# Opening loads split unevenly: a smaller first transfer, first-block operands and opening products taken in three row pieces

A Trainium2 kernel in raw Bass, reviewed for correctness before it was run.

## The reference

~~~python
import numpy as np
import jax
import jax.numpy as jnp
def _softmax(x, axis=-1):
    return jax.nn.softmax(x, axis=axis)
def _gelu(x):
    return jax.nn.gelu(x, approximate=True)
def _silu(x):
    return jax.nn.silu(x)
def _sigmoid(x):
    return jax.nn.sigmoid(x)
def _layernorm(x, axis=-1, eps=1e-05):
    m = jnp.mean(x, axis=axis, keepdims=True)
    v = jnp.var(x, axis=axis, keepdims=True)
    return (x - m) / jnp.sqrt(v + eps)
def _scatter_add(tgt, idx, src, axis=0):
    return tgt.at[idx].add(src)
def _segment_sum(src, seg, n):
    return jax.ops.segment_sum(src, seg, n)
kernel_name = 'mk_cond_resid_d1_seqx_r2_7f8ea8'
def setup_inputs(seed: int=0):
    np.random.seed(seed)
    _w = jnp.asarray
    def _rec_inputs():
        import jax
        import jax.numpy as jnp
        _rk = jax.random.key(seed)
        x = -5.722e-05 + 0.9998 * jax.random.normal(jax.random.fold_in(_rk, 1), (2, 2048, 512), jnp.float32)
        _lenS = 2048 - jax.random.randint(jax.random.fold_in(_rk, 7), (2,), 0, max(1, 2048 // 4) + 1, jnp.int32)
        _lenS2 = 2048 - jax.random.randint(jax.random.fold_in(_rk, 8), (2,), 0, max(1, 2048 // 4) + 1, jnp.int32)
        cond_1024 = -0.0142567 + 1.00875 * jax.random.normal(jax.random.fold_in(_rk, 11), (2, 512), jnp.float32)
        return (x, cond_1024)
    x, cond_1024 = _rec_inputs()
    def _L0_cond_setup():
        import jax, jax.numpy as jnp
        import numpy as np
        MODEL_DIM = 512
        NUM_HEADS = 16
        HEAD_DIM = MODEL_DIM // NUM_HEADS
        BATCH = 16
        KEY_LEN = 2048
        key = jax.random.key(seed)
        ks = jax.random.split(key, 10)
        u = lambda k, shape: jax.random.uniform(k, shape, jnp.float32, -0.5, 0.5)
        return {'hidden_states': jax.random.normal(ks[0], (BATCH, 1, MODEL_DIM), jnp.float32), 'key_value_states': jax.random.normal(ks[1], (BATCH, KEY_LEN, MODEL_DIM), jnp.float32), 'Wq': u(ks[2], (MODEL_DIM, MODEL_DIM)), 'bq': u(ks[3], (MODEL_DIM,)), 'Wk': u(ks[4], (MODEL_DIM, MODEL_DIM)), 'bk': u(ks[5], (MODEL_DIM,)), 'Wv': u(ks[6], (MODEL_DIM, MODEL_DIM)), 'bv': u(ks[7], (MODEL_DIM,)), 'Wo': u(ks[8], (MODEL_DIM, MODEL_DIM)), 'bo': u(ks[9], (MODEL_DIM,))}
    _L0_cond_all = _L0_cond_setup()
    _L0_cond_in = {k: v for k, v in _L0_cond_all.items() if k in ('Wq', 'bq', 'Wk', 'bk', 'Wv', 'bv', 'Wo', 'bo')}
    del _L0_cond_all
    return {'x': x, 'cond_1024': cond_1024, 'L0_cond_Wq': _L0_cond_in['Wq'], 'L0_cond_bq': _L0_cond_in['bq'], 'L0_cond_Wk': _L0_cond_in['Wk'], 'L0_cond_bk': _L0_cond_in['bk'], 'L0_cond_Wv': _L0_cond_in['Wv'], 'L0_cond_bv': _L0_cond_in['bv'], 'L0_cond_Wo': _L0_cond_in['Wo'], 'L0_cond_bo': _L0_cond_in['bo']}
def reference(x, cond_1024, L0_cond_Wq, L0_cond_bq, L0_cond_Wk, L0_cond_bk, L0_cond_Wv, L0_cond_bv, L0_cond_Wo, L0_cond_bo):
    import jax
    import jax.numpy as jnp
    def _L0_cond_ref(hidden_states, key_value_states, Wq, bq, Wk, bk, Wv, bv, Wo, bo):
        import jax, jax.numpy as jnp
        import numpy as np
        MODEL_DIM = 512
        NUM_HEADS = 16
        HEAD_DIM = MODEL_DIM // NUM_HEADS
        BATCH = 16
        KEY_LEN = 2048
        B, K = (key_value_states.shape[0], key_value_states.shape[1])
        H, Dh = (NUM_HEADS, HEAD_DIM)
        q = hidden_states @ Wq.T + bq
        k = key_value_states @ Wk.T + bk
        v = key_value_states @ Wv.T + bv
        q = q.reshape(B, 1, H, Dh).transpose(0, 2, 1, 3)
        k = k.reshape(B, K, H, Dh).transpose(0, 2, 1, 3)
        v = v.reshape(B, K, H, Dh).transpose(0, 2, 1, 3)
        q = q / jnp.sqrt(jnp.asarray(Dh, q.dtype))
        scores = jnp.einsum('bhqd,bhkd->bhqk', q, k)[:, :, 0, :]
        attn = jnp.clip(scores, 0.0, 1.0)
        context = attn[..., None] * v
        context = context.transpose(0, 2, 1, 3).reshape(B, K, H * Dh)
        output = context @ Wo.T + bo
        return output
    x = x + _L0_cond_ref(cond_1024[:, None, :], x, L0_cond_Wq, L0_cond_bq, L0_cond_Wk, L0_cond_bk, L0_cond_Wv, L0_cond_bv, L0_cond_Wo, L0_cond_bo)
    return x
_drawn_inputs = setup_inputs
def setup_inputs(seed=0):
    import zlib
    import numpy as np
    out = dict(_drawn_inputs(seed))
    spreads = {}
    factors = {'L0_cond_bo': 5.945}
    for name, (base, spread) in spreads.items():
        noise = np.random.default_rng([zlib.crc32(name.encode()), seed]).standard_normal(out[name].shape)
        drawn = base * np.exp(spread * noise) if base else spread * noise
        out[name] = jnp.asarray(drawn.astype(out[name].dtype))
    for name, factor in factors.items():
        out[name] = (out[name] * factor).astype(out[name].dtype)
    return out
~~~

## The kernel before

This version passed the check below.

Parts that the change does not touch are left out, as marked.

~~~python
from contextlib import ExitStack
import numpy as np
import concourse.bass as bass
from concourse import mybir
P = 128
BATCH = 2
LEN = 2048
D = 512
HEADS = 16
HEAD_DIM = D // HEADS
KT = D // P
MT = D // P
NT = D // P
ROWS = 512
SUPERS = 4
HALF = 2 * ROWS
WBLOCK = 2 * 256
WARM_UP = 9
SCALE = float(HEAD_DIM) ** -0.5
SIDE = P // 2
COPIES = SIDE // HEADS
C_SAME = 0
C_HEAD = C_SAME + P
C_ONE = C_HEAD + HEADS
C_COND = C_ONE + 2 * BATCH * HEADS
C_COLS = C_COND + KT * BATCH
C_ALL = C_COLS + 4 * MT
F32 = mybir.dt.float32
F32R = mybir.dt.float32r
ALU = mybir.AluOpType
ACT = mybir.ActivationFunctionType
B11, B21, T2, T1, T3, T4, B22 = range(7)
W11, W12, S2, S1, S3, W22, S4 = range(7)
W21 = S3
Q11, Q12, Q21, Q22 = range(4)
FIRST_PHASE_KINDS = (B11, B21, T3, B22)
VALUES, OUTPUTS = "values", "outputs"
PHASES = ((VALUES, 0), (VALUES, 1), (OUTPUTS, 0), (VALUES, 2), (OUTPUTS, 1), (VALUES, 3), (OUTPUTS, 2), (OUTPUTS, 3))
LAST = len(PHASES) - 1
VALUES_AT = [PHASES.index((VALUES, s)) for s in range(SUPERS)]
OUTPUTS_AT = [PHASES.index((OUTPUTS, s)) for s in range(SUPERS)]
LAST_PIECES = ((0, 0, ROWS), (1, 0, ROWS // 2), (1, ROWS // 2, ROWS // 2))
def made(kind, phase):
    return phase + (kind in FIRST_PHASE_KINDS)
def build(nc, first_t, w21_t, x_t, wv_t, wo_t, wq_t, wk_t, constants, out_t):
    with ExitStack() as ctx:
        def sb(name, shape, dtype=F32):
            return ctx.enter_context(nc.sbuf_tensor(name, shape, dtype))
        def sem(name):
            return ctx.enter_context(nc.semaphore(name))
        x_raw = sb("x_raw", [P, 4, HALF])
        x_sum = sb("x_sum", [P, HALF])
        work = [sb(f"work{n}", [P, 4, HALF]) for n in range(3)]
        form_hi = sb("form_hi", [P, 7, 2, ROWS], F32R)
        form_lo = sb("form_lo", [P, 7, 2, ROWS], F32R)
        wv_hi = sb("wv_hi", [P, 7, 2, 256], F32R)
        wv_lo = sb("wv_lo", [P, 7, 2, 256], F32R)
        wo_hi = sb("wo_hi", [P, 7, 2, 256], F32R)
# ... lines 59 to 65 left out
        q_sum = sb("q_sum", [P, MT, BATCH])
        q_heads = sb("q_heads", [P, MT, BATCH * HEADS])
        a_full = sb("a_full", [P, 6, BATCH * HEADS])
        bk_q = sb("bk_q", [P, MT, BATCH])
        c_score = sb("c_score", [P, BATCH])
        cond = const[:, C_COND:C_COND + KT * BATCH].rearrange("p (k b) -> p k b", k=KT)
        bq, bk, bv, bo = (const[:, C_COLS + n * MT:C_COLS + (n + 1) * MT] for n in range(4))
        warm = nc.const_aps.tensor(1.0, [P, ROWS], dtype=mybir.dt.bfloat16)
        cond_home, q_home = (of[:, S4, :, :].rearrange("p t n -> p (t n)") for of in (wo_hi, wo_lo))
        cond_parts = cond_home.rearrange("p (k n) -> p k n", k=KT)
        q_parts = q_home.rearrange("p (m n) -> p m n", m=MT)
        q_rows, a_rows = relu[:, 0, :], relu[:, 1, :]
        first_x = [work[1][:, k, 0:ROWS] for k in range(2)]
        w11_raw = work[1][:, 0:2, ROWS:ROWS + 256]
        w21_raw = x_sum[:, 0:WBLOCK].rearrange("p (k n) -> p k n", k=2)
        second_w = {form: x_raw[:, Q11, n * WBLOCK:(n + 1) * WBLOCK].rearrange("p (k n) -> p k n", k=2)
                    for n, form in enumerate((W12, W22))}
        wv_raw = {W11: w11_raw, W21: w21_raw, **second_w}
        wv_sums = work[1][:, 2:4, :]
        wo_raw, wo_sums = work[2][:, 0:2, :], work[2][:, 2:4, :]
        def wblock(raw, n):
            return raw.rearrange("p t (b n) -> p (t b) n", n=WBLOCK)[:, n, :]
        def wq_raw(k):
            return work[0][:, (Q12, Q22)[k // 2], k % 2 * ROWS:(k % 2 + 1) * ROWS]
        def wk_raw(m):
            return wblock(wo_sums, m)
        def qk_tile(of, k):
            return of[:, (T1, T2)[k // 2], k % 2, :]
        banks = [ctx.enter_context(nc.psum_tensor(name, [P, 2, ROWS], F32)) for name in ("bank_x", "bank_y", "bank_z")]
        score_bank = [ctx.enter_context(nc.psum_tensor(f"score_bank{h}", [P, ROWS], F32)) for h in range(2)]
# ... lines 96 to 101 left out
        def side(phase):
            return banks[1 - phase % 2]
        last_bank = banks[2]
        def last_piece(piece):
            j, row, width = LAST_PIECES[piece]
            return score_bank[0][:, 0:width] if piece == 2 else last_bank[:, j, row:row + width]
        first_loaded = [sem(f"first_loaded{n}") for n in range(2)]
        w21_loaded, wv_loaded = sem("w21_loaded"), sem("wv_loaded")
        wo_loaded = sem("wo_loaded")
        small_loaded = sem("small_loaded")
        wq_loaded = [sem(f"wq_loaded{h}") for h in range(2)]
        wk_loaded = [sem(f"wk_loaded{h}") for h in range(2)]
        x_loaded = [sem(f"x_loaded{q}") for q in range(4)]
        first_half_hi, first_half_lo = sem("first_half_hi"), sem("first_half_lo")
        x_t1_ready, x_t2_ready = sem("x_t1_ready"), sem("x_t2_ready")
        x_t3_ready, x_t4_ready = sem("x_t3_ready"), sem("x_t4_ready")
        residual_added = [sem(f"residual_added{q}") for q in range(4)]
        stored = [sem(f"stored{q}") for q in range(4)]
        wv_sum_ready = [sem(f"wv_sum_ready{n}") for n in range(4)]
        wo_sum_ready = [sem(f"wo_sum_ready{n}") for n in range(4)]
        wv_hi_ready = [sem(f"wv_hi_ready{form}") for form in range(7)]
        wv_lo_ready = [sem(f"wv_lo_ready{form}") for form in range(7)]
        wo_hi_ready = [sem(f"wo_hi_ready{form}") for form in range(7)]
        wo_lo_ready = [sem(f"wo_lo_ready{form}") for form in range(7)]
        wk_hi_ready, wk_lo_ready = sem("wk_hi_ready"), sem("wk_lo_ready")
        wq_hi_ready, wq_lo_ready = sem("wq_hi_ready"), sem("wq_lo_ready")
# ... lines 128 to 149 left out
        out21_ready = sem("out21_ready")
        def wait(eng, semaphore, count):
            if count > 0:
                eng.wait_ge(semaphore, count)
        def context_set(s):
            return work[s % 2]
# ... lines 156 to 178 left out
        def _(sp):
            def load_x(s, q):
                sp.dma_start(x_raw[:, q, :], x_t[s, q]).then_inc(x_loaded[q], 16)
            def reload_x(s, kind, q):
                before = VALUES_AT[s - 1]
                sp.wait_ge(hi_ready[kind], made(kind, before))
                sp.wait_ge(lo_ready[kind], made(kind, before))
                load_x(s, q)
            def next_x(s):
                if s > 1:
                    sp.wait_ge(lo_ready[T4], made(T4, VALUES_AT[s - 1]))
                else:
                    for n in (0, 2):
                        sp.wait_ge(wv_sum_ready[n], 1)
                    for form in second_w:
                        sp.wait_ge(wv_lo_ready[form], 1)
                reload_x(s, B11, Q11)
                reload_x(s, T3, Q12)
                reload_x(s, B22, Q22)
                reload_x(s, B21, Q21)
            def swap_scores(s, half):
                sp.wait_ge(score_copied, score_number(s, half) + 1)
                wait(sp, scores_summed, score_number(s, half) - 1)
                for to, of in ((0, SIDE), (SIDE, 0)):
                    sp.dma_start(score_others[to:to + SIDE, half, :],
                                 score_rows[of:of + SIDE, half, :]).then_inc(scores_swapped[half], 16)
            def store(s, q):
                sp.wait_ge(residual_added[q], 16 * (s + 1))
                sp.dma_start(out_t[s, q], output_set(s)[:, q, :]).then_inc(stored[q], 16)
            for k in range(2):
                sp.dma_start(work[1][:, k, 0:ROWS + 256], first_t[k]).then_inc(first_loaded[k], 16)
            sp.dma_start(x_sum[:, 0:WBLOCK], w21_t).then_inc(w21_loaded, 16)
            sp.dma_start(x_raw[:, Q11, :], wv_t).then_inc(wv_loaded, 16)
            load_x(0, Q21)
            sp.dma_start(const[:, :], constants).then_inc(small_loaded, 16)
            for h in range(2):
                sp.dma_start(work[0][:, (Q12, Q22)[h], :], wq_t[:, h, :]).then_inc(wq_loaded[h], 16)
            load_x(0, Q12)
            load_x(0, Q22)
            for h in range(2):
                sp.dma_start(wo_sums[:, h, :], wk_t[:, h, :]).then_inc(wk_loaded[h], 16)
            sp.dma_start(wo_raw.rearrange("p t n -> p (t n)"), wo_t.rearrange("p b n -> p (b n)")).then_inc(wo_loaded, 16)
            next_x(1)
            swap_scores(0, 0)
# ... lines 223 to 234 left out
            store(1, Q22)
            sp.wait_ge(hi_ready[T3], made(T3, VALUES_AT[3]))
            sp.wait_ge(lo_ready[T3], made(T3, VALUES_AT[3]))
            sp.dma_start(x_raw[:, Q12, :], x_t[3, Q12]).then_inc(x_loaded[Q12], 16)
            store(1, Q21)
            swap_scores(3, 0)
# ... lines 241 to 246 left out
            for q, ready, count in ((Q11, out11_added, LAST), (Q22, out22_added, LAST + 1)):
                sp.wait_ge(ready, count)
                sp.dma_start(out_t[3, q], output_set(3)[:, q, :]).then_inc(stored[q], 16)
            for j in range(2):
                sp.wait_ge(out21_ready, j + 1)
                sp.dma_start(out_t[3, Q21, :, j * ROWS:(j + 1) * ROWS],
                             output_set(3)[:, Q21, j * ROWS:(j + 1) * ROWS]).then_inc(stored[Q21], 16)
            for piece, (j, row, width) in enumerate(LAST_PIECES):
                at = slice(j * ROWS + row, j * ROWS + row + width)
                sp.wait_ge(out12_added, LAST + piece)
                sp.dma_start(out_t[3, Q12, :, at], output_set(3)[:, Q12, at]).then_inc(stored[Q12], 16)
            for q, count in ((Q11, SUPERS), (Q22, SUPERS), (Q21, SUPERS + 1), (Q12, SUPERS - 1 + len(LAST_PIECES))):
                sp.wait_ge(stored[q], 16 * count)
        @block.tensor
        def _(pe):
            def operand_ready(kind, phase):
                pe.wait_ge(hi_ready[kind], made(kind, phase))
                pe.wait_ge(lo_ready[kind], made(kind, phase))
            def product(phase, kind, form, bank, grows=False):
                what, s = PHASES[phase]
                operand_ready(kind, phase)
                w_hi, w_lo = (wv_hi, wv_lo) if what == VALUES else (wo_hi, wo_lo)
                if what == VALUES and phase == 1:
                    pe.wait_ge(wv_hi_ready[form], wv_count(form))
                    pe.wait_ge(wv_lo_ready[form], wv_count(form))
                if what == OUTPUTS and s == 0:
                    pe.wait_ge(wo_hi_ready[form], 1)
# ... lines 274 to 312 left out
            def scores(s, half):
# ... lines 314 to 326 left out
                return mm
            def first_product(bank, form, kind, first, last, between=None):
                terms = [(wv_hi, form_hi), (wv_hi, form_lo), (wv_lo, form_hi)]
                if kind == B21:
                    terms = [terms[0], terms[2], terms[1]]
                for w, y in terms:
                    pe.wait_ge((wv_lo_ready if w is wv_lo else wv_hi_ready)[form], 2 if form == W11 else 1)
                    pe.wait_ge((lo_ready if y is form_lo else hi_ready)[kind], 1)
                    for k in range(2):
                        for j in range(2):
                            mm = pe.matmul(bank[:, j, :], w[:, form, k, j * P:(j + 1) * P], y[:, kind, k, :],
                                           start=first and w is terms[0][0] and y is terms[0][1] and k == 0,
                                           stop=last and w is terms[2][0] and y is terms[2][1] and k == 1)
                            if last and w is terms[2][0] and y is terms[2][1] and k == 1:
                                mm.then_inc(first_done, 1)
                    if between and w is terms[0][0] and y is terms[0][1]:
                        between()
                return mm
            def opening_products():
                for bank, form in ((banks[0], W11), (banks[1], W21)):
                    for k in range(2):
                        for w, y in ((wv_hi, form_hi), (wv_lo, form_hi), (wv_hi, form_lo)):
                            pe.wait_ge((wv_lo_ready if w is wv_lo else wv_hi_ready)[form], k + 1 if form == W11 else 1)
                            if k == 0:
                                pe.wait_ge(first_half_lo if y is form_lo else first_half_hi, 1)
                            else:
                                pe.wait_ge((lo_ready if y is form_lo else hi_ready)[B11], 1)
                            for j in range(2):
                                pe.matmul(bank[:, j, :], w[:, form, k, j * P:(j + 1) * P], y[:, B11, k, :],
                                          start=k == 0 and w is wv_hi and y is form_hi, stop=False)
            def rows(out, vectors, hi_semaphore, lo_semaphore):
                pe.wait_ge(hi_semaphore, KT)
                for k in range(KT):
                    pe.matmul(out[:, :], vectors[:, k, :], qk_tile(form_hi, k), start=k == 0, stop=False)
                pe.wait_ge(lo_semaphore, KT)
                for k in range(KT):
                    mm = pe.matmul(out[:, :], vectors[:, k, :], qk_tile(form_lo, k), start=False, stop=k == KT - 1)
                return mm
            def last_pieces(kind, form, grows):
                operand_ready(kind, LAST)
                for piece, (j, row, width) in enumerate(LAST_PIECES):
                    at = slice(j * P, (j + 1) * P)
# ... lines 369 to 393 left out
            pe.wait_ge(first_out[Q11], 2)
            first_product(banks[0], W21, T3, True, False, between=score_weight_rows).then_inc(w21_done, 1)
            pe.wait_ge(q_ready, 2)
            pe.matmul(c_psum, const[:, C_SAME:C_SAME + P], bk_q[:, :, :], start=True, stop=True)
# ... lines 398 to 441 left out
        def _(act):
            def hi(kind, phase):
                what, s = PHASES[phase]
                if what == VALUES:
                    semaphore, count = {
                        B11: (x_loaded[Q11], loads(Q11, s)), B21: (x_loaded[Q21], loads(Q21, s)),
                        B22: (x_loaded[Q22], loads(Q22, s)),
                        T1: (x_t1_ready, s), T2: (x_t2_ready, s), T3: (x_t3_ready, s), T4: (x_t4_ready, s)}[kind]
                    act.wait_ge(semaphore, count)
                else:
                    semaphore = {B11: context_ready[Q11], B21: context_ready[Q21], B22: context_ready[Q22],
                                 T1: c_t1_ready, T2: c_t2_ready, T3: c_t3_ready, T4: c_t4_ready}[kind]
                    act.wait_ge(semaphore, s + 1)
                before, s_before = PHASES[phase - 1]
                if phase == 1 and kind in (T1, T2):
# ... lines 457 to 459 left out
                else:
                    wait(act, done[kind], 2 * (phase - 1))
                nc.scalar.copy(flat(form_hi, kind), raw(kind, phase)).then_inc(hi_ready[kind], 1)
            def home_free(phase, q):
                what, s = PHASES[phase]
                if what == VALUES and s == 1:
                    for ready in wv_sum_ready:
                        act.wait_ge(ready, 1)
                    if q in (Q11, Q12):
                        act.wait_ge(lo_ready[B11], 1)
                    for form, count in {Q11: ((W11, 2),), Q12: ((W11, 2),), Q21: ((S1, 1), (S2, 1)),
                                        Q22: ((S4, 1), (S3, wv_count(S3)))}[q]:
                        act.wait_ge(wv_lo_ready[form], count)
                elif (what == VALUES and s > 1) or (what == OUTPUTS and s == 3):
                    old = OUTPUTS_AT[s - 2] if what == VALUES else OUTPUTS_AT[2]
                    for kind in {Q11: (T4,), Q12: (T3,), Q21: (B21, T4), Q22: (B22, T2, T3)}[q]:
                        act.wait_ge(lo_ready[kind], made(kind, old))
                elif s == 0:
                    for ready in wo_sum_ready:
                        act.wait_ge(ready, 1)
                    for form in {Q11: (W11, W12), Q12: (W22,), Q21: (S1, S2), Q22: (S3, S4)}[q]:
                        act.wait_ge(wo_lo_ready[form], 1)
                else:
                    act.wait_ge(stored[q], 16 * s)
            def copy_out(phase, q, of, scale, semaphore, done_semaphore, done_count):
                what, s = PHASES[phase]
                bias = bv if what == VALUES else bo
                home_free(phase, q)
                for j in range(2):
                    act.wait_ge(done_semaphore, done_count + j + 1)
                    tile = 2 * (q in (Q21, Q22)) + j
                    nc.scalar.activation(result_set(phase)[:, q, j * ROWS:(j + 1) * ROWS], of[:, j, :], ACT.Identity,
                                         bias=bias[:, tile:tile + 1], scale=scale).then_inc(semaphore, 1)
            def copy_b11(phase):
                copy_out(phase, Q11, grown(phase), 1.0, b11_copied, done[B11], 2 * (phase - 1))
# ... lines 495 to 500 left out
            def copy_scores(s, half):
                act.wait_ge(score_done, score_number(s, half) + 1)
                wait(act, relu_ready, score_number(s, half) - 1)
                nc.scalar.copy(score_rows[:, half, :], score_bank[half][:, :]).then_inc(score_copied, 1)
            def relu_scores(s, half):
                act.wait_ge(scores_summed, score_number(s, half) + 1)
# ... lines 507 to 513 left out
            def first_hi(kind, q):
                act.wait_ge(x_loaded[q], 16)
                nc.scalar.copy(flat(form_hi, kind), x_raw[:, q, :]).then_inc(hi_ready[kind], 1)
            def w21_part():
                act.wait_ge(w21_loaded, 16)
                nc.scalar.copy(wv_hi[:, W21, :, :], w21_raw).then_inc(wv_hi_ready[W21], 1)
            def wv_part(form):
                act.wait_ge(wv_loaded, 16)
                nc.scalar.copy(wv_hi[:, form, :, :], second_w[form]).then_inc(wv_hi_ready[form], 1)
            def wv_sum_part(form, n):
                act.wait_ge(wv_sum_ready[n], 1)
                if form == S3:
                    act.wait_ge(w21_done, 1)
                nc.scalar.copy(flat(wv_hi, form), wblock(wv_sums, n)).then_inc(wv_hi_ready[form], 1)
            def first_values(q, bank, count):
                act.wait_ge(small_loaded, 16)
                if q in (Q12, Q22):
                    act.wait_ge(wq_lo_ready, KT)
                for j in range(2):
                    act.wait_ge(first_done, count + j + 1)
                    tile = 2 * (q in (Q21, Q22)) + j
                    nc.scalar.activation(context_set(0)[:, q, j * ROWS:(j + 1) * ROWS], bank[:, j, :], ACT.Identity,
                                         bias=bv[:, tile:tile + 1], scale=1.0).then_inc(first_out[q], 1)
            def first_half(k, semaphore):
                act.wait_ge(first_loaded[k], 16)
                nc.scalar.copy(form_hi[:, B11, k, :], first_x[k]).then_inc(semaphore, 1)
            def wq_part(k):
                act.wait_ge(wq_loaded[k // 2], 16)
                nc.scalar.copy(qk_tile(form_hi, k), wq_raw(k)).then_inc(wq_hi_ready, 1)
            def copy_q_rows():
                act.wait_ge(q_rows_done, 1)
                nc.scalar.copy(q_rows, q_rows_psum[:, :]).then_inc(q_rows_ready, 1)
            def copy_a_rows():
                act.wait_ge(a_rows_done, 1)
                nc.scalar.copy(a_rows, a_rows_psum[:, :]).then_inc(a_rows_ready, 1)
            def wk_part(m):
                act.wait_ge(wk_loaded[m // 2], 16)
                act.wait_ge(q_rows_done, 1)
                nc.scalar.copy(qk_tile(form_hi, m), wk_raw(m)).then_inc(wk_hi_ready, 1)
            def wo_part(form, n):
                act.wait_ge(wo_loaded, 16)
                nc.scalar.copy(flat(wo_hi, form), wblock(wo_raw, n)).then_inc(wo_hi_ready[form], 1)
            def wo_sum_part(form, n):
                act.wait_ge(wo_sum_ready[n], 1)
                if form == S4:
                    act.wait_ge(q_rows_done, 1)
                nc.scalar.copy(flat(wo_hi, form), wblock(wo_sums, n)).then_inc(wo_hi_ready[form], 1)
            first_half(0, first_half_hi)
            first_half(1, hi_ready[B11])
            w21_part()
            wv_part(W12)
            wv_part(W22)
            first_hi(B21, Q21)
            wv_sum_part(S1, 0)
            wq_part(0)
            wq_part(1)
            wv_sum_part(S2, 1)
            wq_part(2)
            wq_part(3)
            first_hi(T3, Q12)
            wv_sum_part(S4, 2)
# ... lines 575 to 686 left out
        def _(pool):
            def add_residual(s, q, semaphore, count):
                pool.wait_ge(semaphore, count)
                pool.dma_start(output_set(s)[:, q, :], x_t[s, q], accum_op=ALU.add).then_inc(residual_added[q], 16)
            nc.gpsimd.memset(cond_home.bitcast(F32), 0.0).then_inc(zeros_ready, 1)
            nc.gpsimd.memset(q_home.bitcast(F32), 0.0).then_inc(zeros_ready, 1)
# ... lines 693 to 701 left out
        def _(dve):
            def lo_part(to, of, hi):
                return nc.vector.tensor_tensor(to, of, hi.bitcast(F32), ALU.subtract)
            def lo(kind, phase):
                dve.wait_ge(hi_ready[kind], made(kind, phase))
                lo_part(flat(form_lo, kind), raw(kind, phase), flat(form_hi, kind)).then_inc(lo_ready[kind], 1)
            def sum_scores(s, half):
                dve.wait_ge(scores_swapped[half], 32 * (s + 1))
                nc.vector.tensor_tensor(score_rows[:, half, :], score_rows[:, half, :], score_others[:, half, :],
                                        ALU.add).then_inc(scores_summed, 1)
            def context(s, q):
                half = q in (Q12, Q22)
                phase = VALUES_AT[s]
                semaphore, count = {Q11: (out11_added, phase), Q21: (out21_copied, 2 * phase),
                                    Q12: (out12_added, phase), Q22: (out22_added, phase)}[q]
                if s == 0:
                    semaphore, count = first_out[q], 2
                dve.wait_ge(semaphore, count)
                dve.wait_ge(relu_ready, score_number(s, half) + 1)
                nc.vector.scalar_tensor_tensor(
                    out=pair(context_set(s), q), in0=relu[:, half:half + 1, :].to_broadcast([P, 2, ROWS]), scalar=1.0,
                    in1=pair(context_set(s), q), op0=ALU.min, op1=ALU.mult).then_inc(context_ready[q], 1)
            def add_out(phase, q, bank, kind, copied, semaphore):
                dve.wait_ge(done[kind], 2 * phase)
                dve.wait_ge(copied, 2 * phase)
                if phase == LAST:
                    dve.wait_ge(x_added[q], 1)
                to = pair(result_set(phase), q)
                nc.vector.tensor_tensor(to, bank[:, :, :], to, ALU.add).then_inc(semaphore, 1)
            def add_out11(phase):
                add_out(phase, Q11, side(phase), B21, b11_copied, out11_added)
# ... lines 733 to 736 left out
            def context_t1(phase):
                s = PHASES[phase][1]
                dve.wait_ge(hi_ready[B11], made(B11, phase))
                dve.wait_ge(context_ready[Q11], s + 1)
                dve.wait_ge(context_ready[Q12], s + 1)
# ... lines 742 to 749 left out
            def context_t2(phase):
                s = PHASES[phase][1]
                dve.wait_ge(hi_ready[T1], made(T1, phase))
                dve.wait_ge(c_t1_ready, s + 1)
                dve.wait_ge(context_ready[Q22], s + 1)
                blocks = context_set(s)
                nc.vector.tensor_tensor(blocks[:, Q11, :], blocks[:, Q11, :], blocks[:, Q22, :], ALU.add).then_inc(c_t2_ready, 1)
            def context_t4(phase):
                s = PHASES[phase][1]
                dve.wait_ge(hi_ready[T2], made(T2, phase))
                dve.wait_ge(c_t2_ready, s + 1)
                dve.wait_ge(context_ready[Q21], s + 1)
                blocks = context_set(s)
                nc.vector.tensor_tensor(blocks[:, Q11, :], blocks[:, Q11, :], blocks[:, Q21, :], ALU.add).then_inc(c_t4_ready, 1)
            def x_t1(phase):
# ... lines 765 to 767 left out
                if s == 1:
                    dve.wait_ge(wv_lo_ready[W21], 1)
                    dve.wait_ge(wv_sum_ready[0], 1)
                    dve.wait_ge(wv_sum_ready[3], 1)
# ... lines 772 to 777 left out
            def x_t2(phase):
                s = PHASES[phase][1]
                dve.wait_ge(hi_ready[T1], made(T1, phase))
                dve.wait_ge(x_t1_ready, s)
                dve.wait_ge(x_loaded[Q22], loads(Q22, s))
                nc.vector.tensor_tensor(x_sum[:, :], x_sum[:, :], x_raw[:, Q22, :], ALU.add).then_inc(x_t2_ready, 1)
            def x_t4(phase):
                s = PHASES[phase][1]
                dve.wait_ge(hi_ready[T2], made(T2, phase))
                dve.wait_ge(x_t2_ready, s)
                dve.wait_ge(x_loaded[Q21], loads(Q21, s))
# ... lines 789 to 795 left out
            def last_out21(j):
                dve.wait_ge(done[T4], 2 * LAST - 1 + j)
                at = slice(j * ROWS, (j + 1) * ROWS)
                nc.vector.scalar_tensor_tensor(
                    out=output_set(3)[:, Q21, at], in0=grown(LAST)[:, j, :], scalar=bo[:, 2 + j:3 + j],
                    in1=x_raw[:, Q21, at], op0=ALU.add, op1=ALU.add).then_inc(out21_ready, 1)
            def last_out22():
                dve.wait_ge(x_added[Q22], 1)
# ... lines 804 to 808 left out
                                        to[:, 0:split], ALU.add).then_inc(out22_added, 1)
                dve.wait_ge(done[T1], 2 * (LAST - 1) + apart + 1)
                nc.vector.tensor_tensor(to[:, split:], last_piece(apart), to[:, split:], ALU.add).then_inc(out22_added, 1)
            def last_out12(piece):
                dve.wait_ge(done[B22], 2 * (LAST - 1) + piece + 1)
                dve.wait_ge(x_added[Q12], 1)
                j, row, width = LAST_PIECES[piece]
                to = output_set(3)[:, Q12, j * ROWS + row:j * ROWS + row + width]
                nc.vector.tensor_tensor(to, last_piece(piece), to, ALU.add).then_inc(out12_added, 1)
            def first_lo(kind, q):
                dve.wait_ge(hi_ready[kind], 1)
                lo_part(flat(form_lo, kind), x_raw[:, q, :], flat(form_hi, kind)).then_inc(lo_ready[kind], 1)
            def first_half(k, semaphore, ready):
                dve.wait_ge(semaphore, 1)
                lo_part(form_lo[:, B11, k, :], first_x[k], form_hi[:, B11, k, :]).then_inc(ready, 1)
            def w11_hi(k):
                dve.wait_ge(first_loaded[k], 16)
                nc.vector.tensor_copy(wv_hi[:, W11, k, :], w11_raw[:, k, :]).then_inc(wv_hi_ready[W11], 1)
            def w11_part(k):
                dve.wait_ge(wv_hi_ready[W11], k + 1)
                lo_part(wv_lo[:, W11, k, :], w11_raw[:, k, :], wv_hi[:, W11, k, :]).then_inc(wv_lo_ready[W11], 1)
            def w21_part():
                dve.wait_ge(wv_hi_ready[W21], 1)
                lo_part(wv_lo[:, W21, :, :], w21_raw, wv_hi[:, W21, :, :]).then_inc(wv_lo_ready[W21], 1)
            def wv_part(form):
                dve.wait_ge(wv_hi_ready[form], 1)
                lo_part(wv_lo[:, form, :, :], second_w[form], wv_hi[:, form, :, :]).then_inc(wv_lo_ready[form], 1)
            def wv_sum_part(form, n):
                dve.wait_ge(wv_hi_ready[form], wv_count(form))
                lo_part(flat(wv_lo, form), wblock(wv_sums, n), flat(wv_hi, form)).then_inc(wv_lo_ready[form], 1)
            def wq_part(k):
                dve.wait_ge(wq_hi_ready, k + 1)
                lo_part(qk_tile(form_lo, k), wq_raw(k), qk_tile(form_hi, k)).then_inc(wq_lo_ready, 1)
            def wk_part(m):
                dve.wait_ge(q_rows_done, 1)
                dve.wait_ge(wk_hi_ready, m + 1)
                lo_part(qk_tile(form_lo, m), wk_raw(m), qk_tile(form_hi, m)).then_inc(wk_lo_ready, 1)
            def wo_part(form, n):
                dve.wait_ge(wo_hi_ready[form], 1)
                lo_part(flat(wo_lo, form), wblock(wo_raw, n), flat(wo_hi, form)).then_inc(wo_lo_ready[form], 1)
            def wo_sum_part(form, n):
                dve.wait_ge(wo_hi_ready[form], 1)
                if form == S4:
                    dve.wait_ge(a_rows_done, 1)
                lo_part(flat(wo_lo, form), wblock(wo_sums, n), flat(wo_hi, form)).then_inc(wo_lo_ready[form], 1)
            def split_cond():
                dve.wait_ge(small_loaded, 16)
                dve.wait_ge(zeros_ready, 4)
                nc.vector.tensor_copy(cond_parts[:, :, 0:BATCH], cond[:, :, :]).then_inc(cond_hi_ready, 1)
                dve.wait_ge(cond_hi_ready, 1)
                lo_part(cond_parts[:, :, BATCH:2 * BATCH], cond[:, :, :], cond_parts[:, :, 0:BATCH]).then_inc(cond_ready, 1)
            def scale_q():
                dve.wait_ge(q_done, 1)
# ... lines 862 to 888 left out
            def split_a(b):
# ... lines 890 to 897 left out
                dve.wait_ge(a_ready, 3 * b + 1)
                lo_part(rows(a_for_hi, SIDE), copies, rows(a_for_hi, 0)).then_inc(a_ready, 1)
            def sum_c():
                dve.wait_ge(a_done, 1)
                nc.vector.tensor_reduce(c_score[:, :], c_psum.rearrange("p m b -> p b m"), mybir.AxisListType.X,
                                        ALU.add).then_inc(c_ready, 1)
            def wv_sum(n):
# ... lines 905 to 909 left out
                for k in range(2):
                    dve.wait_ge(first_loaded[k], 16)
                sums = [wblock(wv_sums, m).rearrange("p (k n) -> p k n", k=2) for m in range(4)]
                a, b, op = ((wv_raw[W21], wv_raw[W22], ALU.subtract), (sums[0], wv_raw[W11], ALU.subtract),
                            (wv_raw[W12], sums[1], ALU.add), (wv_raw[W11], wv_raw[W21], ALU.subtract))[n]
                nc.vector.tensor_tensor(sums[n], a, b, op).then_inc(wv_sum_ready[n], 1)
            def wo_sum(n):
                dve.wait_ge(wo_loaded, 16)
                dve.wait_ge(wk_lo_ready, KT)
                if n in (1, 3):
                    dve.wait_ge(wo_sum_ready[n // 2], 1)
                a, b, op = ((wblock(wo_raw, 2), wblock(wo_raw, 3), ALU.subtract),
                            (wblock(wo_sums, 0), wblock(wo_raw, 0), ALU.subtract),
                            (wblock(wo_raw, 0), wblock(wo_raw, 2), ALU.subtract),
                            (wblock(wo_raw, 1), wblock(wo_sums, 1), ALU.add))[n]
                nc.vector.tensor_tensor(wblock(wo_sums, n), a, b, op).then_inc(wo_sum_ready[n], 1)
            w11_hi(0)
            w11_part(0)
            first_half(0, first_half_hi, first_half_lo)
            w11_hi(1)
            w11_part(1)
            first_half(1, hi_ready[B11], lo_ready[B11])
            w21_part()
            wv_part(W12)
            wv_part(W22)
            wv_sum(0)
            first_lo(B21, Q21)
            split_cond()
            wv_sum(1)
            wq_part(0)
            wq_part(1)
            wv_sum(2)
            wq_part(2)
            wq_part(3)
# ... lines 944 to 1115 left out
def kernel(x, cond_1024, L0_cond_Wq, L0_cond_bq, L0_cond_Wk, L0_cond_bk, L0_cond_Wv, L0_cond_bv, L0_cond_Wo,
           L0_cond_bo):
    import concourse.bacc as bacc
    from concourse.bass_utils import run_bass_kernel_spmd
    x, cond, Wq, bq, Wk, bk, Wv, bv, Wo, bo = (
        np.asarray(a) for a in (x, cond_1024, L0_cond_Wq, L0_cond_bq, L0_cond_Wk, L0_cond_bk, L0_cond_Wv,
                                L0_cond_bv, L0_cond_Wo, L0_cond_bo))
    def in_by_out(w):
        w = by_value_tile(w).reshape(P, MT, KT, P)
        return w.transpose(3, 2, 1, 0).reshape(P, KT, D)
    x_t = x.reshape(SUPERS, 2, ROWS, 2, 2, P).transpose(0, 3, 1, 5, 4, 2).reshape(SUPERS, 4, P, HALF)
    wv_blocks = in_blocks(in_by_out(Wv))
    laid = {
        "first_t": np.stack([np.concatenate([x_t[0, Q11, :, k * ROWS:(k + 1) * ROWS],
                                             wv_blocks[:, 0, k * 256:(k + 1) * 256]], axis=1) for k in range(2)]),
        "w21_t": wv_blocks[:, 2],
        "x_t": x_t,
        "wv_t": np.concatenate([wv_blocks[:, 1], wv_blocks[:, 3]], axis=1),
        "wo_t": in_blocks(by_value_tile(Wo.T)),
        "wq_t": in_by_out(Wq).reshape(P, 2, 2 * D),
        "wk_t": by_value_tile(Wk).reshape(P, 2, 2 * D),
        "constants": constant_columns(cond, np.stack([by_value_tile(bq), by_value_tile(bk), by_value_tile(bv),
                                                      bo.reshape(NT, P).T], axis=1)),
    }
    laid = {name: np.ascontiguousarray(a) for name, a in laid.items()}
    nc = bacc.Bacc("TRN2", target_bir_lowering=False, num_devices=1)
    ins = [nc.dram_tensor(name, a.shape, mybir.dt.from_np(a.dtype), kind="ExternalInput").ap()
           for name, a in laid.items()]
    out = nc.dram_tensor("out_t", (SUPERS, 4, P, HALF), F32, kind="ExternalOutput").ap()
# ... lines 1145 to 1149 left out
~~~

## The change

The change lets the tensor engine start sooner by making the first DMA smaller: 256 rows of the first x half together with the first half of W11. The other 768 columns of that x block and the second half of W11 follow in one transfer that fills a whole 1024-column row of `work[1]`. The hi and lo parts of B11 are then made in three pieces listed in `first_at`, and the opening W11 products run piece by piece into `banks[0]`, followed by the W21 products. One warm-up matmul is dropped because real work begins earlier.

~~~diff
--- before.py
+++ after.py
@@ -14,9 +14,10 @@
 ROWS = 512
 SUPERS = 4
 HALF = 2 * ROWS
 WBLOCK = 2 * 256
-WARM_UP = 9
+WARM_UP = 8
+FIRST = 256
 SCALE = float(HEAD_DIM) ** -0.5
 SIDE = P // 2
 COPIES = SIDE // HEADS
 C_SAME = 0
@@ -41,9 +42,9 @@
 OUTPUTS_AT = [PHASES.index((OUTPUTS, s)) for s in range(SUPERS)]
 LAST_PIECES = ((0, 0, ROWS), (1, 0, ROWS // 2), (1, ROWS // 2, ROWS // 2))
 def made(kind, phase):
     return phase + (kind in FIRST_PHASE_KINDS)
-def build(nc, first_t, w21_t, x_t, wv_t, wo_t, wq_t, wk_t, constants, out_t):
+def build(nc, first_t, second_t, w21_t, x_t, wv_t, wo_t, wq_t, wk_t, constants, out_t):
     with ExitStack() as ctx:
         def sb(name, shape, dtype=F32):
             return ctx.enter_context(nc.sbuf_tensor(name, shape, dtype))
         def sem(name):
@@ -74,10 +75,13 @@
         cond_home, q_home = (of[:, S4, :, :].rearrange("p t n -> p (t n)") for of in (wo_hi, wo_lo))
         cond_parts = cond_home.rearrange("p (k n) -> p k n", k=KT)
         q_parts = q_home.rearrange("p (m n) -> p m n", m=MT)
         q_rows, a_rows = relu[:, 0, :], relu[:, 1, :]
-        first_x = [work[1][:, k, 0:ROWS] for k in range(2)]
-        w11_raw = work[1][:, 0:2, ROWS:ROWS + 256]
+        first_x = [work[1][:, 0, 0:FIRST], work[1][:, 1, 0:ROWS - FIRST], work[1][:, 1, ROWS - FIRST:HALF - FIRST]]
+        w11_first, w11_step = FIRST, 2 * HALF - FIRST - 256 - FIRST
+        w11_raw = work[1][:, :, :].rearrange("p t n -> p (t n)")[:, w11_first:w11_first + 2 * w11_step].rearrange(
+            "p (k n) -> p k n", k=2)[:, :, 0:256]
+        first_at = [(0, slice(0, FIRST)), (0, slice(FIRST, ROWS)), (1, slice(0, ROWS))]
         w21_raw = x_sum[:, 0:WBLOCK].rearrange("p (k n) -> p k n", k=2)
         second_w = {form: x_raw[:, Q11, n * WBLOCK:(n + 1) * WBLOCK].rearrange("p (k n) -> p k n", k=2)
                     for n, form in enumerate((W12, W22))}
         wv_raw = {W11: w11_raw, W21: w21_raw, **second_w}
@@ -111,9 +115,9 @@
         small_loaded = sem("small_loaded")
         wq_loaded = [sem(f"wq_loaded{h}") for h in range(2)]
         wk_loaded = [sem(f"wk_loaded{h}") for h in range(2)]
         x_loaded = [sem(f"x_loaded{q}") for q in range(4)]
-        first_half_hi, first_half_lo = sem("first_half_hi"), sem("first_half_lo")
+        first_rows_hi, first_rows_lo = sem("first_rows_hi"), sem("first_rows_lo")
         x_t1_ready, x_t2_ready = sem("x_t1_ready"), sem("x_t2_ready")
         x_t3_ready, x_t4_ready = sem("x_t3_ready"), sem("x_t4_ready")
         residual_added = [sem(f"residual_added{q}") for q in range(4)]
         stored = [sem(f"stored{q}") for q in range(4)]
@@ -204,10 +208,10 @@
                                  score_rows[of:of + SIDE, half, :]).then_inc(scores_swapped[half], 16)
             def store(s, q):
                 sp.wait_ge(residual_added[q], 16 * (s + 1))
                 sp.dma_start(out_t[s, q], output_set(s)[:, q, :]).then_inc(stored[q], 16)
-            for k in range(2):
-                sp.dma_start(work[1][:, k, 0:ROWS + 256], first_t[k]).then_inc(first_loaded[k], 16)
+            sp.dma_start(work[1][:, 0, 0:FIRST + 256], first_t).then_inc(first_loaded[0], 16)
+            sp.dma_start(work[1][:, 1, :], second_t).then_inc(first_loaded[1], 16)
             sp.dma_start(x_sum[:, 0:WBLOCK], w21_t).then_inc(w21_loaded, 16)
             sp.dma_start(x_raw[:, Q11, :], wv_t).then_inc(wv_loaded, 16)
             load_x(0, Q21)
             sp.dma_start(const[:, :], constants).then_inc(small_loaded, 16)
@@ -342,19 +346,24 @@
                     if between and w is terms[0][0] and y is terms[0][1]:
                         between()
                 return mm
             def opening_products():
-                for bank, form in ((banks[0], W11), (banks[1], W21)):
-                    for k in range(2):
-                        for w, y in ((wv_hi, form_hi), (wv_lo, form_hi), (wv_hi, form_lo)):
-                            pe.wait_ge((wv_lo_ready if w is wv_lo else wv_hi_ready)[form], k + 1 if form == W11 else 1)
-                            if k == 0:
-                                pe.wait_ge(first_half_lo if y is form_lo else first_half_hi, 1)
-                            else:
-                                pe.wait_ge((lo_ready if y is form_lo else hi_ready)[B11], 1)
-                            for j in range(2):
-                                pe.matmul(bank[:, j, :], w[:, form, k, j * P:(j + 1) * P], y[:, B11, k, :],
-                                          start=k == 0 and w is wv_hi and y is form_hi, stop=False)
+                for piece, (k, at) in enumerate(first_at):
+                    for w, y in ((wv_hi, form_hi), (wv_lo, form_hi), (wv_hi, form_lo)):
+                        pe.wait_ge((wv_lo_ready if w is wv_lo else wv_hi_ready)[W11], k + 1)
+                        if k == 0:
+                            pe.wait_ge(first_rows_lo if y is form_lo else first_rows_hi, piece + 1)
+                        else:
+                            pe.wait_ge((lo_ready if y is form_lo else hi_ready)[B11], 1)
+                        for j in range(2):
+                            pe.matmul(banks[0][:, j, at], w[:, W11, k, j * P:(j + 1) * P], y[:, B11, k, at],
+                                      start=piece == 0 and w is wv_hi and y is form_hi, stop=False)
+                for k in range(2):
+                    for w, y in ((wv_hi, form_hi), (wv_lo, form_hi), (wv_hi, form_lo)):
+                        pe.wait_ge((wv_lo_ready if w is wv_lo else wv_hi_ready)[W21], 1)
+                        for j in range(2):
+                            pe.matmul(banks[1][:, j, :], w[:, W21, k, j * P:(j + 1) * P], y[:, B11, k, :],
+                                      start=k == 0 and w is wv_hi and y is form_hi, stop=False)
             def rows(out, vectors, hi_semaphore, lo_semaphore):
                 pe.wait_ge(hi_semaphore, KT)
                 for k in range(KT):
                     pe.matmul(out[:, :], vectors[:, k, :], qk_tile(form_hi, k), start=k == 0, stop=False)
@@ -533,11 +542,12 @@
                     act.wait_ge(first_done, count + j + 1)
                     tile = 2 * (q in (Q21, Q22)) + j
                     nc.scalar.activation(context_set(0)[:, q, j * ROWS:(j + 1) * ROWS], bank[:, j, :], ACT.Identity,
                                          bias=bv[:, tile:tile + 1], scale=1.0).then_inc(first_out[q], 1)
-            def first_half(k, semaphore):
-                act.wait_ge(first_loaded[k], 16)
-                nc.scalar.copy(form_hi[:, B11, k, :], first_x[k]).then_inc(semaphore, 1)
+            def first_rows(piece, semaphore):
+                act.wait_ge(first_loaded[piece > 0], 16)
+                k, at = first_at[piece]
+                nc.scalar.copy(form_hi[:, B11, k, at], first_x[piece]).then_inc(semaphore, 1)
             def wq_part(k):
                 act.wait_ge(wq_loaded[k // 2], 16)
                 nc.scalar.copy(qk_tile(form_hi, k), wq_raw(k)).then_inc(wq_hi_ready, 1)
             def copy_q_rows():
@@ -557,10 +567,11 @@
                 act.wait_ge(wo_sum_ready[n], 1)
                 if form == S4:
                     act.wait_ge(q_rows_done, 1)
                 nc.scalar.copy(flat(wo_hi, form), wblock(wo_sums, n)).then_inc(wo_hi_ready[form], 1)
-            first_half(0, first_half_hi)
-            first_half(1, hi_ready[B11])
+            first_rows(0, first_rows_hi)
+            first_rows(1, first_rows_hi)
+            first_rows(2, hi_ready[B11])
             w21_part()
             wv_part(W12)
             wv_part(W22)
             first_hi(B21, Q21)
@@ -817,11 +828,12 @@
                 nc.vector.tensor_tensor(to, last_piece(piece), to, ALU.add).then_inc(out12_added, 1)
             def first_lo(kind, q):
                 dve.wait_ge(hi_ready[kind], 1)
                 lo_part(flat(form_lo, kind), x_raw[:, q, :], flat(form_hi, kind)).then_inc(lo_ready[kind], 1)
-            def first_half(k, semaphore, ready):
-                dve.wait_ge(semaphore, 1)
-                lo_part(form_lo[:, B11, k, :], first_x[k], form_hi[:, B11, k, :]).then_inc(ready, 1)
+            def first_rows(piece, semaphore, count, ready):
+                dve.wait_ge(semaphore, count)
+                k, at = first_at[piece]
+                lo_part(form_lo[:, B11, k, at], first_x[piece], form_hi[:, B11, k, at]).then_inc(ready, 1)
             def w11_hi(k):
                 dve.wait_ge(first_loaded[k], 16)
                 nc.vector.tensor_copy(wv_hi[:, W11, k, :], w11_raw[:, k, :]).then_inc(wv_hi_ready[W11], 1)
             def w11_part(k):
@@ -924,12 +936,13 @@
                             (wblock(wo_raw, 1), wblock(wo_sums, 1), ALU.add))[n]
                 nc.vector.tensor_tensor(wblock(wo_sums, n), a, b, op).then_inc(wo_sum_ready[n], 1)
             w11_hi(0)
             w11_part(0)
-            first_half(0, first_half_hi, first_half_lo)
+            first_rows(0, first_rows_hi, 1, first_rows_lo)
             w11_hi(1)
+            first_rows(1, first_rows_hi, 2, first_rows_lo)
             w11_part(1)
-            first_half(1, hi_ready[B11], lo_ready[B11])
+            first_rows(2, hi_ready[B11], 1, lo_ready[B11])
             w21_part()
             wv_part(W12)
             wv_part(W22)
             wv_sum(0)
@@ -1125,10 +1138,10 @@
         return w.transpose(3, 2, 1, 0).reshape(P, KT, D)
     x_t = x.reshape(SUPERS, 2, ROWS, 2, 2, P).transpose(0, 3, 1, 5, 4, 2).reshape(SUPERS, 4, P, HALF)
     wv_blocks = in_blocks(in_by_out(Wv))
     laid = {
-        "first_t": np.stack([np.concatenate([x_t[0, Q11, :, k * ROWS:(k + 1) * ROWS],
-                                             wv_blocks[:, 0, k * 256:(k + 1) * 256]], axis=1) for k in range(2)]),
+        "first_t": np.concatenate([x_t[0, Q11, :, 0:FIRST], wv_blocks[:, 0, 0:256]], axis=1),
+        "second_t": np.concatenate([x_t[0, Q11, :, FIRST:], wv_blocks[:, 0, 256:]], axis=1),
         "w21_t": wv_blocks[:, 2],
         "x_t": x_t,
         "wv_t": np.concatenate([wv_blocks[:, 1], wv_blocks[:, 3]], axis=1),
         "wo_t": in_blocks(by_value_tile(Wo.T)),
~~~

## The check

The check is the build for the chip, then a run in the instruction-level simulator with its race detector on. The run must end, and the outputs must be finite and agree with the reference within bounds. The ways it can end:

A. it passes
B. a data race: two accesses to the same memory (SBUF, PSUM or DRAM) that nothing orders, a PSUM bank conflict among them
C. a semaphore race: a wait that different increments can meet, or an increment or clear that is not ordered with a wait and can change what the wait sees
D. deadlock or hang: instructions wait on each other for ever, whether the build finds the cycle, the simulator stops, or the run times out
E. NaN or inf turns up in an output or on the way
F. wrong values: finite, but they differ from the reference by more than the check allows
G. a read of memory that was never written or still holds another tile's data, or an access out of bounds
H. the build refuses the kernel: no space, an operand or instruction that the hardware rules do not allow, or a check of the builder such as low-precision accumulation
I. the chip stops the program with an error

## The review, before the run

**Staging layout in `work[1]` (flat columns, HALF = 1024, FIRST = 256).**
- `work[1][:, 0, 0:FIRST + 256]` receives `first_t`: x columns 0..255 at 0..255, and W11 k=0 at 256..511.
- `work[1][:, 1, :]` receives `second_t`, which is `x_t[0, Q11, :, FIRST:]` (768 columns) followed by `wv_blocks[:, 0, 256:]` (256 columns). So x columns 256..1023 lie at 1024..1791 and W11 k=1 lies at 1792..2047.

**`first_x`.** The pieces are flat 0..255, 1024..1279 and 1280..1791. These are k=0 rows 0..255, k=0 rows 256..511, and k=1 rows 0..511. All three agree with `first_at`.

**`w11_raw`: the place that deserves the least trust.** The view starts at 256 and steps by `2 * HALF - FIRST - 256 - FIRST` = 2048 − 768 = 1280. The slice 256..2815 is cut into two runs of 1280, and the first 256 columns of each are kept.
- k=0 reads 256..511, which is correct.
- k=1 reads 1536..1791. W11 k=1 starts at 1792, so the step needed is 1536, that is `2 * HALF - 256 - FIRST`. The expression subtracts FIRST once too often.

Columns 1536..1791 hold x columns 768..1023, that is k=1 rows 256..511 of the first block. `w11_hi(1)` and `w11_part(1)` therefore split x data as weights. `wv_sum(1)` and `wv_sum(3)` read the same `wv_raw[W11]`, so the sum forms carry the wrong half too.

Nothing reads 1792..2047 as weights. For 128 inputs by 256 outputs, weights of standard deviation about 0.29 become normal x values of about 1. The error in the affected v elements is near sqrt(128)·1.04 ≈ 12, against a true v of about 6.5. The clip does not remove it, and the output product spreads it over the output channels.

**Does something else fire first?**
- Initialisation: 1536..1791 was written by the second DMA, and `w11_hi(1)` waits `first_loaded[1]` at 16. The values are ordinary finite x, so there is no unwritten read and no NaN.
- Bounds: 2816 is below 4096. The slice splits evenly by two, so the view is legal.
- Overwrite of the staging area: `wv_sums` starts at 2048. Super 1's copies into Q11 and Q12 wait every `wv_sum_ready`, `lo_ready[B11]` and `wv_lo_ready[W11]` at 2. The pieces 0 and 1 lo subtractions precede the one that signals `lo_ready[B11]` on the same in-order engine.
- Semaphores: ACT raises `first_rows_hi` twice and `hi_ready[B11]` once. DVE waits for 1, 2 and 1, and raises `first_rows_lo` twice and `lo_ready[B11]` once. PE waits `piece + 1` for pieces 0 and 1, then B11 at 1. Each is raised by one engine in order.
- Deadlock: DVE now runs `w11_hi(1)`, `first_rows(1)`, `w11_part(1)`. ACT's first three copies depend only on loads, so no cycle forms. `wv_hi_ready[W11]` and `wv_lo_ready[W11]` still reach 2.
- W21 loop: it drops its B11 waits, but piece 2 has already made PE wait on them. `first_done` counts are untouched.
- PSUM: `start` is set only for piece 0, once for each `j` bank. The Trainium skill's PSUM page says that a starting matmul clears the written bits of its whole 2 KiB bank. Columns 256..511 are therefore overwritten by piece 1's first term, then accumulated. k=1 adds over all 512 columns. This is sound.
- Shapes: `second_t` is 768 + 256 = 1024 columns, matching its destination. The `build` argument order matches the order of `laid`.
- `WARM_UP` from 9 to 8 affects timing only.

Numerics of the hi/lo split are unchanged. The one suspicion left open is the W11 stride, and arithmetic confirms it.

A 4%, B 3%, C 1%, D 1%, E 1%, F 87%, G 1%, H 2%, I 0%.

Forecast: F

## The result

The version gave wrong values.

~~~text
output 0 (2, 2048, 512): relative error 1.290e+00 (under 2e-2 is asked for); farthest at (0, 431, 428): 287.435302734375 for 39.98822784423828
~~~

## The repair

A later version passed the same check. Against the failing version:

~~~diff
--- before.py
+++ after.py
@@ -71,19 +71,19 @@
         c_score = sb("c_score", [P, BATCH])
         cond = const[:, C_COND:C_COND + KT * BATCH].rearrange("p (k b) -> p k b", k=KT)
         bq, bk, bv, bo = (const[:, C_COLS + n * MT:C_COLS + (n + 1) * MT] for n in range(4))
         warm = nc.const_aps.tensor(1.0, [P, ROWS], dtype=mybir.dt.bfloat16)
         cond_home, q_home = (of[:, S4, :, :].rearrange("p t n -> p (t n)") for of in (wo_hi, wo_lo))
         cond_parts = cond_home.rearrange("p (k n) -> p k n", k=KT)
         q_parts = q_home.rearrange("p (m n) -> p m n", m=MT)
         q_rows, a_rows = relu[:, 0, :], relu[:, 1, :]
         first_x = [work[1][:, 0, 0:FIRST], work[1][:, 1, 0:ROWS - FIRST], work[1][:, 1, ROWS - FIRST:HALF - FIRST]]
-        w11_first, w11_step = FIRST, 2 * HALF - FIRST - 256 - FIRST
+        w11_first, w11_step = FIRST, 2 * HALF - 256 - FIRST
         w11_raw = work[1][:, :, :].rearrange("p t n -> p (t n)")[:, w11_first:w11_first + 2 * w11_step].rearrange(
             "p (k n) -> p k n", k=2)[:, :, 0:256]
         first_at = [(0, slice(0, FIRST)), (0, slice(FIRST, ROWS)), (1, slice(0, ROWS))]
         w21_raw = x_sum[:, 0:WBLOCK].rearrange("p (k n) -> p k n", k=2)
         second_w = {form: x_raw[:, Q11, n * WBLOCK:(n + 1) * WBLOCK].rearrange("p (k n) -> p k n", k=2)
                     for n, form in enumerate((W12, W22))}
         wv_raw = {W11: w11_raw, W21: w21_raw, **second_w}
         wv_sums = work[1][:, 2:4, :]
         wo_raw, wo_sums = work[2][:, 0:2, :], work[2][:, 2:4, :]
~~~

## Why

**The fault.** One line gives the distance between the two halves of the raw W11 block in `work[1]`:

`w11_first, w11_step = FIRST, 2 * HALF - FIRST - 256 - FIRST`

With `FIRST` = 256 and `HALF` = 1024 the step is 1280. Counting flat columns over the rows of `work[1]`:

- `first_t` fills 0..511: x columns 0..255, then W11 k=0 at 256..511.
- `second_t` fills 1024..2047: x columns 256..1023 at 1024..1791, then W11 k=1 at 1792..2047.

The two W11 halves are 1792 − 256 = 1536 columns apart. `w11_raw` places its k=1 half at 256 + 1280 = 1536 and keeps 1536..1791. Those columns hold x columns 768..1023. By the transpose that makes `x_t`, they are features 128..255 of rows 256..511 of batch 0.

**How it reaches the output.** `w11_hi(1)` and `w11_part(1)` split that x data into the hi and lo weights of W11 k=1. `wv_sum(1)` and `wv_sum(3)` read `wv_raw[W11]` directly, and `wv_sum(2)` inherits it through `sums[1]`. Every semaphore is met and every byte read was written, so the run ends with finite, wrong values.

**Size.** In the affected block, 128 weights per value channel are replaced by numbers of variance about 1, where the true variance is 1/12. The error in v is about sqrt(128 · 13/12) ≈ 11.8, against a true v of sqrt(512/12) ≈ 6.5. Every form built from W11 takes it from the same view, directly or through an earlier sum. If the products combine as an exact block product with a wrong W11, 256 of the 512 value channels are hit. The expected relative error is then about 0.707 · 11.8 / 6.5 ≈ 1.28. The tool reports 1.290.

The farthest point, (0, 431, 428), also fits. Row 431 is one of the rows taken as weights, so one value channel there gains the row's dot product with itself over 128 features, about 128. The output projection then spreads this, scaled by the channel's clipped score, over the output channels. No entry of Wo exceeds 0.5 in size, so this term alone accounts for about 64 at most of the difference of 247.

**The repair.** It changes this one line:

`w11_first, w11_step = FIRST, 2 * HALF - 256 - FIRST`

The step becomes 1536 and the k=1 half is read from 1792..2047, where the DMA put it. The slice now ends at 3328, still inside the 4096 columns, and still splits evenly in two. This cures the cause: it corrects the address and touches no wait. The repair shows no other changed line. The three row pieces, the `start` rule in `opening_products`, the new semaphores and `WARM_UP = 8` are not in the repair, and the repaired version passed with that hunk as the only difference shown.

**Not settled.** The tool's definition of relative error is not shown, nor are the lines that combine the seven products. The match to 1.290 is therefore strong support rather than a derivation. No per-channel comparison was run.

## On a chip

The fault would do the same harm on a chip: the wrong columns are written, in bounds and correctly ordered, so x data would be loaded as weights and the output would be wrong with no error. This rests on the addresses in the code; no chip run is shown.

## The review in hindsight

The forecast was right and the cause was named exactly. The deciding step was to lay both DMA destinations out as flat columns and then evaluate the view's second half: "k=1 reads 1536..1791. W11 k=1 starts at 1792". The review even gave the repaired expression, `2 * HALF - 256 - FIRST`.

It also argued against the competing outcomes. It showed that 1536..1791 had been written and waited for, that the slice stayed in bounds and split evenly, and that the new semaphore counts matched. That left wrong values as by far the likeliest outcome, at 87%.

One small gap is that it rightly named `wv_sum(1)` and `wv_sum(3)` as readers of the view but did not mention `wv_sum(2)`, which adds `sums[1]`. It also stopped at per-element errors of 12 against 6.5. Taking half of the channels as affected would have put the relative error near 1.28, close to the reported 1.290.

## What to carry to other kernels

When a staging layout is repacked, write down the flat column range that each DMA fills and evaluate every view over it at each index, the second half included. A view whose first block is right proves nothing about its stride. A wrong stride that lands on written, in-bounds data which the existing waits already cover can leave only the value comparison to notice, as here. Where a stride is a sum of named constants, check it as the difference of two start addresses.
